# A change to a kernel

A Trainium2 kernel in raw Bass. Each change is traced through the code before it is run; then its result is given, and at the end why.

## The inputs

From the reference program:

~~~python
kernel_name = 'mk_recurrent_d2_jaxref_r8_7746d0'
~~~

The reference program's inputs, by name, type and shape:

~~~text
L0_attn_x: float32 [16, 256, 128]
L0_attn_Wq: float32 [128, 128]
L0_attn_bq: float32 [128]
L0_attn_Wk: float32 [128, 128]
L0_attn_bk: float32 [128]
L0_attn_Wv: float32 [128, 128]
L0_attn_bv: float32 [128]
L0_attn_Wo: float32 [128, 128]
L0_attn_bo: float32 [128]
L0_attn_rel_bias: float32 [16, 257]
L0_ffn_W1: float32 [8, 128, 512]
L0_ffn_b1: float32 [8, 512]
L0_ffn_W2: float32 [8, 512, 128]
L0_ffn_b2: float32 [8, 128]
L0_ffn_gate_W: float32 [128, 8]
L0_ffn_shared_W: float32 [128, 128]
L0_ffn_shared_b: float32 [128]
L0_ffn_gamma: float32 [128]
L0_ffn_beta: float32 [128]
L1_attn_norm_weight: float32 [128]
L1_attn_w_qkv: float32 [384, 128]
L1_attn_temperature: float32 [8, 1, 1]
L1_attn_w_out: float32 [128, 128]
L1_ffn_rW1: float32 [128, 256]
L1_ffn_rb1: float32 [256]
L1_ffn_rW2: float32 [256, 4]
L1_ffn_rb2: float32 [4]
L1_ffn_We1: float32 [4, 128, 512]
L1_ffn_be1: float32 [4, 512]
L1_ffn_We2: float32 [4, 512, 128]
L1_ffn_be2: float32 [4, 128]
~~~

## The kernel

This version passes the check below. Parts that the changes do not touch are left out, as marked.

~~~python
import concourse.bass as bass
from concourse import mybir
from contextlib import ExitStack
import itertools
NB, S, D = 16, 256, 128
P = 128
T = NB * S // P
H0, DK = 16, 8
MAXREL = 128
NREL = 2 * MAXREL + 1
E0, E1, HID = 8, 4, 512
HC = HID // P
H1, DH1 = 8, 16
TS = 256
# ... lines 15 to 20 left out
NWB = 4
# ... lines 22 to 26 left out
TA = T // 2
LEAD = 10
OUT_PARTS = ((0, 12), (12, 19), (19, 25), (25, 29), (29, T))
CHUNKS = (((0, 8), (8, 16), (16, 24), (24, T)), ((0, 12), (12, 19), (19, 25), (25, T)))
GATED = ((0,), (1,), (2,), (3, 4))
MID1, MID2 = 19, 25
# ... lines 33 to 42 stand in the diff
PAIRS = (TOK - TD * P) * TOPK // TS
NBLK = SINGLES + 2 * PAIRS
NJ0, NJ1 = -(-tiles_for(E0, TOK) // NWB) * NWB, SINGLES + PAIRS
LONELY = (9, 13, 17)
SPANS = ((0, 2), (2, 5), (5, 7))
FIRST = (0, TD)
DENSE = (0, NDJ)
# ... lines 50 to 53 left out
assert NFULL <= -(-((MID1 - TD) * P * TOPK - E1 * (TS - 1)) // TS) and LONELY[-1] < NJB
# ... lines 55 to 57 left out
    before = sum(s < j for s in LONELY)
    return before if j in LONELY else SINGLES + j - before
def first_block(j):
    at = place_of(j)
    return at if at < SINGLES else SINGLES + 2 * (at - SINGLES)
# ... lines 63 to 70 left out
NSLOT = max(NJ0, NJ1) * TS
EMPTIES = [-(-n // (P * 4)) for n in (NJ0 * TS, (NBLK + 2) * P)]
# ... lines 73 to 90 left out
class Steps:
# ... lines 92 to 96 left out
    def sync(self):
        at = self.base + self.k
        self.eng.wait_ge(self.sem, at if self.it is None else self.it * self.per + at)
# ... lines 100 to 115 left out
def rotation():
    order, table = [0, 2, 1], [{}, {}]
    for u in range(2):
        for t in range(NPAIR):
            for what in ("scores", "maxima"):
                at = order.pop(1 if (what, t) == ("scores", 0) else 0)
                table[u][what, t] = at
                order.append(at)
# ... lines 124 to 126 left out
LAST_TURN = {at: order for order, at in enumerate(
# ... lines 128 to 132 left out
def staged(stages, lo=0, hi=NB):
    for i in range(lo, hi + max(lag for _, lag in stages)):
        for stage, lag in stages:
            if lo <= i - lag < hi:
                stage(i - lag, (i - lag) % 2, (i - lag) // 2)
# ... lines 138 to 143 left out
def one(ap, at):
    return ap[:, at, :] if isinstance(at, int) else ap[:, bass.ds(at, 1), :].rearrange("p o d -> p (o d)")
# ... lines 146 to 150 left out
def build(nc, x, wpack, vectors, shb, relb, wcat0, wcat1, out):
# ... lines 152 to 159 left out
    with ctx:
# ... lines 161 to 176 left out
        at = 0
# ... lines 178 to 181 left out
        wqk_sb, wv_sb, gate_sb, shw_sb, wo_sb, wqk1_sb, wv1_sb, wo1_sb, rw1_sb, rb1_sb, rw2_sb, cols = parts
# ... lines 183 to 193 left out
        ident = sb("ident", [P, P])
# ... lines 195 to 204 left out
        stats = sb("stats", [P, T, 6])
# ... lines 206 to 211 left out
        lg = sb("lg", [P, T, E0])
# ... lines 213 to 222 left out
        ejf = sb("ejf", [P, NSLOT // TS])
        ejg = sb("ejg", [P, NSLOT // TS])
        shift = sb("shift", [P, T])
        cw = sb("cw", [P, TD * E1])
        widx = sb("widx", [P, NSLOT // TS], i32)
        ridx = sb("ridx", [P, NJ1], i32)
        xT = [sb(f"xT{u}", [P, 2 * P]) for u in range(2)]
# ... lines 230 to 232 left out
        def carve(home=work[:, :], size=13312):
            at = [0]
            def take(n, dt=fp32):
                words = n if dt == fp32 else n // 2
                a = home[:, at[0]:at[0] + words]
                at[0] += words
                assert at[0] <= size, at
# ... lines 240 to 263 left out
        hb = [take(HC * TS).rearrange("p (c s) -> p c s", c=HC) for _ in range(2)]
# ... lines 265 to 268 left out
        xTd = [biasA[:, :, :].rearrange("p h b -> p (h b)").bitcast(fp32)[:, b * S:(b + 1) * S] for b in range(NB // 2)]
        take = carve(biasT[:, :, :].rearrange("p h b -> p (h b)"), H0 * BW)
        cc = [take(D) for _ in range(2)]
        uu = take(NB * D).rearrange("p (b o) -> p b o", b=NB)
        pr = [take(2 * D) for _ in range(2)]
        wqkT = take(2 * D)
        x2 = [take(2 * D).rearrange("p (j d) -> p j d", j=2) for _ in range(2)]
# ... lines 276 to 287 left out
        wide = [ctx.enter_context(nc.psum_tensor(f"wide{i}", [P, 1024], fp32)) for i in range(4)]
        bank = [wide[i // 2][:, i % 2 * 512:(i % 2 + 1) * 512] for i in range(8)]
# ... lines 290 to 296 left out
        s_fill = sem("fills_made")
        s_xgz = [sem(f"xg{l}_emptied") for l in range(2)]
        s_dve, s_pool, s_act = sem("dve_steps"), sem("pool_steps"), sem("act_steps")
        block = ctx.enter_context(nc.Block())
        def gated(b):
            return wide[1 + b % 2 if b < LONE else 1]
        def turned_bank(b):
            return bank[b % 2 if b == 1 or b >= NB // 2 else 0]
        def hidden_bank(b):
            return bank[4 + b % 2 if b >= NB // 2 else 1]
        def logit_rows(h):
# ... lines 308 to 313 stand in the diff
            return {n: sem(f"{phase}{l}_{n}") for n in names}
        PRE = ["xs", "T", "xT", "gs", "lg"]
        KEPT_LOGITS = (2 + NB, 2 + 2)
        pre = [phase_sems("pre", 0, PRE + ["sh", "shb", "shg", "qkv", "qkf", "hi", "v", "split", "pieces", "stored0", "stored1", "stored2"]),
               phase_sems("pre", 1, PRE + ["rh1", "rhs"])]
        ROU = ["lgx", "exped", "A", "cum", "kept", "slots", "routed", "scattered", "tail"]
        rou = [phase_sems("route", l, ROU) for l in range(2)]
        MOE = ["W0", "W1", "W2", "W3", "T", "xT", "up", "gelu", "down", "yb", "y", "ids"]
        s_rows = [sem(f"rows{v}_loaded") for v in range(NWB)]
        s_kept = [sem(f"outputs{v}_stored") for v in range(NWB)]
        moe = [phase_sems("experts", l, MOE) for l in range(2)]
        COM = ["z", "silu", "x1"]
        s_chosen = [sem(f"choices{q}_fetched") for q in range(4)]
        com = [phase_sems("combine", 0, COM + ["stats", "normed"]), phase_sems("combine", 1, COM + ["dense"])]
        s_out = sem("out_stored")
        A0 = phase_sems("attend", 0, ["init", "stk00", "stk01", "stk10", "stk11", "v_sb", "A", "Ared", "mT", "nmT", "M0", "M1", "B", "Sv", "Sa", "Sp", "E", "PV", "oTs",
                                      "To", "on", "Tn", "onT", "wo", "s", "s2"])
        A1 = phase_sems("attend", 1, ["x2", "C", "Cs", "U", "pr", "uu", "nns", "WT", "G", "gk", "GT", "gm", "mx", "exp", "rs", "an", "M", "Ms", "Pm", "Ps", "F", "s"])
# ... lines 332 to 334 left out
        def _(sp):
# ... lines 336 to 425 left out
            for l, nj in enumerate((NJ0, NJ1)):
# ... lines 427 to 444 left out
                def load_weights(j, v):
                    c = place_of(j) if l else j
                    at = widx[0:1, c:c + 1] if isinstance(j, int) else widx[0:1, bass.ds(j, 1)]
# ... lines 448 to 452 left out
                    sp.dma_start(wb[v], wcat[bass.ds(row, P), :]).then_inc(m[f"W{v}"], 16)
# ... lines 454 to 475 left out
                def fetch(q, k):
                    lo, hi = max(CHUNKS[l][q][0], FIRST[l]), CHUNKS[l][q][1]
                    sp.dma_start(yy[:, k, lo:hi, :], yv[:, k, lo:hi, :]).then_inc(s_chosen[q], 16)
# ... lines 479 to 489 left out
                for j in range(LOOPED[0] * NWB if l == 0 else NWB, nj):
# ... lines 491 to 493 left out
                    if l and j == NJB + 3:
                        sp.wait_ge(com[1]["dense"], 1)
# ... lines 496 to 506 left out
                if l == 0:
                    for e in range(E1):
# ... lines 509 to 513 left out
                        sp.dma_start(wb[e], wcat1[e * P:(e + 1) * P, :]).then_inc(moe[1][f"W{e}"], 16)
# ... lines 515 to 522 left out
            for i, (lo, hi) in enumerate(OUT_PARTS):
                sp.wait_ge(com[1]["x1"], i + 1)
                sp.dma_start(ov[:, lo:hi, :], yy[:, 0, lo:hi, :]).then_inc(s_out, 16)
            sp.wait_ge(s_out, 16 * len(OUT_PARTS))
        @block.gpsimd
        def _(pool):
# ... lines 529 to 550 left out
            g.tensor_copy(jidx[:, :], ejm[:, 0:NSLOT // TS].bitcast(i32)).then_inc(s_c, 1)
# ... lines 552 to 564 left out
            g.tensor_copy(identb[:, :], ident[:, :]).then_inc(s_c, 1)
# ... lines 566 to 571 left out
            def add_shared_bias(q):
                rows = sh_sb[:, q * 8:q * 8 + 8, :]
                g.tensor_tensor(rows, rows, mid(shb_bc[:, :], 8), ALU.add).then_inc(pre[0]["shb"], 1)
# ... lines 575 to 595 left out
            def follow_second_attention(n):
                half = T - FIRST[1]
                if n < half and n >= LEAD and n % 2 == 0:
                    pool.wait_ge(A1["nns"], 2 + min(NB, n - LEAD + 2))
                elif n >= half + LEAD and n % 2 == 0:
                    pool.wait_ge(A1["s"], 1 + min(NB, (n - half - LEAD) * 3 // 4 + 1))
# ... lines 602 to 640 left out
            def store_outputs(l, nj):
                m = moe[l]
                def store(j, v, n=2):
# ... lines 644 to 646 left out
                    for s_ in range(n):
                        g.indirect_dma_start(
                            out=yg_dram[l], out_offset=bass.IndirectOffsetOnAxis(ap=yid[v][:, s_:s_ + 1].bitcast(u32), axis=0),
                            in_=yb[v][:, s_, :], in_offset=None).then_inc(s_kept[v], 16)
# ... lines 651 to 669 left out
        def _(pe):
            mm, tr = nc.tensor.matmul, nc.tensor.transpose
            pe.wait_ge(s_c, 11)
            def pre_pe():
                m = pre[0]
                def transposes(b, u, turn):
                    pe.wait_ge(m["xs"], b + 1)
                    pe.wait_ge(m["xT"], b + 1)
# ... lines 678 to 680 left out
                def project(b, u, turn):
# ... lines 682 to 684 left out
                    pe.wait_ge(m["xT"], b + 3)
# ... lines 686 to 704 left out
            def route_pe(l, ne, prefix, total):
                n, lo = (T - FIRST[l]) * ne, FIRST[l] * ne
                pe.wait_ge(rou[l]["A"], 1)
                pe.wait_ge(pre[l]["lg"], KEPT_LOGITS[l])
                mm(prefix[:, 0:n], below[:, :], rt[3][:, lo:lo + n], start=True, stop=True)
                mm(total[:, 0:n], ones[:, :], rt[3][:, lo:lo + n], start=True, stop=True).then_inc(rou[l]["cum"], 1)
# ... lines 711 to 717 left out
            def max_scores(n, u, turn, t, early=None):
                into = early if early is not None else wide[maxima_buffer(n, u, t)]
# ... lines 720 to 737 left out
                last.then_inc(a["A"], 1)
# ... lines 739 to 751 left out
            def exp_scores(b, u, t, ahead=True):
                if t % 4 == 0:
                    pe.wait_ge(a[f"M{t // 4}"], b * 32 + 32)
                at = scores_buffer(u, t, ahead)
# ... lines 756 to 766 left out
                else:
                    pe.wait_ge(a["Ared"], b * NPAIR + (NPAIR - 1 if LAST_TURN[at] == 0 else NPAIR))
                for k in range(2):
                    for e in range(2):
                        last = mm(wide[at][:, (2 * e + k) * S:(2 * e + k + 1) * S], kst[u][pair_rows(e), place(t), k * P:(k + 1) * P],
                                  qst[u][pair_rows(e), place(t), :], start=True, stop=True)
                last.then_inc(a["B"], 1)
            def weigh_values(b, u, gr, parts=(0, 1)):
# ... lines 775 to 780 left out
                for k in parts:
                    for i in range(4):
                        t, e = 2 * gr + i % 2, i // 2
                        h = head(t, e)
                        at = (2 * e + k) * S
                        lo = h % 2 * (DK + 1)
                        last = mm(PO[32 * i:32 * i + VCOLS, 0:S], vaug[u][:, k, h // 2, lo:lo + VCOLS],
                                  scores[t % NSC][:, at:at + S],
# ... lines 789 to 791 left out
            def transpose_outputs(b):
# ... lines 793 to 795 left out
                for q in range(2):
                    for half in range(2):
                        at = (q * 2 + half) * P
                        last = tr(PX[:, at:at + P], oT[:, half, q * P:(q + 1) * P], ident[:, :])
                last.then_inc(a["To"], 1)
            def transpose_back(b):
# ... lines 802 to 804 left out
                for q in range(2):
                    last = tr(PX[:, q * P:(q + 1) * P], on[:, q, :], ident[:, :])
                last.then_inc(a["Tn"], 1)
            def project_out(b):
                pe.wait_ge(a["onT"], b + 1)
                for q in range(2):
                    last = mm(PX[:, q * D:(q + 1) * D], onT[:, q * P:(q + 1) * P], wo_sb[:, :], start=True, stop=True)
# ... lines 812 to 846 left out
            for name in ("xT", "qkf", "v", "lg", "sh"):
# ... lines 848 to 852 left out
            attend(0, 0, 0, back=0)
            attend(1, 1, 1, back=1)
            with pe.Fori(0, NB // 2 - 2) as it:
                attend(it * 2 + 2, 0, it + 1)
                attend(it * 2 + 3, 1, it + 2)
            attend(NB - 2, 0, NB // 2 - 1)
            XT, HP, YP = bank[0:2], (bank[2:4], bank[4:6]), bank[6:8]
            def up_rows(m, j, v, rows, n=2):
                u = v % 2
                pe.wait_ge(m["gelu"], j * 4 + 4)
                for c in range(HC):
                    last = mm(HP[u][c // 2][:, (c % 2) * TS:(c % 2) * TS + n * P], wb[v][:, c * P:(c + 1) * P], rows,
# ... lines 865 to 877 stand in the diff
                m = moe[l]
                def transposes(j, v, fourth, n=2):
                    pe.wait_ge(s_rows[v], fourth * 16 + (TURNS[l] + 1) * 16)
                    pe.wait_ge(m["xT"], j + 1)
                    for s_ in range(n):
                        last = tr(XT[v % 2][:, s_ * P:(s_ + 1) * P], xg[v][:, s_, 0:D], ident[:, :])
                    last.then_inc(m["T"], 1)
                def up(j, v, fourth, n=2):
                    pe.wait_ge(m[f"W{v}"], fourth * 16 + (32 if l else 16))
                    pe.wait_ge(m["xT"], j + 3)
                    up_rows(m, j + DENSE[l], v, xT[v % 2][:, 0:n * P], n)
                def down(j, v, n=2):
                    down_rows(m, j + DENSE[l], v, n)
# ... lines 891 to 905 left out
            def experts(l, nj):
# ... lines 907 to 917 left out
                for lo, hi in ((1, SPANS[0][1]),) + SPANS[1:] if l else ((1, LOOPED[0]),):
                    with pe.Fori(lo, hi) as it:
# ... lines 920 to 932 left out
            def transpose_normalised(b, u=0, turn=0):
                pe.wait_ge(pre[1]["xs"], b + 1)
                pe.wait_ge(pre[1]["xT"], b + 1 if b == 1 or b >= NB // 2 else b + 2)
                for j in range(2):
                    last = tr(turned_bank(b)[:, j * P:(j + 1) * P], one(xn_sb[1], b * 2 + j)[:, 0:D], ident[:, :])
                last.then_inc(pre[1]["T"], 1)
            def router_hidden(b, u, turn=0):
                pe.wait_ge(pre[1]["xT"], b + 3)
                pe.wait_ge(pre[1]["rhs"], b + 1 if b >= NB // 2 else b + 2)
                for c in range(2):
                    last = mm(hidden_bank(b)[:, c * S:(c + 1) * S], rw1_sb[:, c * P:(c + 1) * P], rows_T(b, u),
                              start=True, stop=True)
                last.then_inc(pre[1]["rh1"], 1)
            def router_logits(b, u, turn=0):
                pe.wait_ge(pre[1]["rhs"], b + 3)
                for j in range(2):
                    at = (b * 2 + j) % TA * E1
                    for c in range(2):
                        last = mm(logit_rows(b // (NB // 2))[:, at:at + E1], rh[u][:, c, j * P:(j + 1) * P],
                                  rw2_sb[:, c, :], start=(c == 0), stop=(c == 1))
                last.then_inc(pre[1]["gs"], 1)
            m = moe[1]
            pe.wait_ge(s_wf, 2)
# ... lines 956 to 994 stand in the diff
                pe.wait_ge(a["x2"], b + 1)
                pe.wait_ge(a["Cs"], b + 1)
                for j in range(2):
                    last = mm(bank[u][:, 0:D], x2[u][:, j, :], x2[u][:, j, :], start=(j == 0), stop=(j == 1))
                last.then_inc(a["C"], 1)
# ... lines 1000 to 1011 stand in the diff
                pe.wait_ge(a["gk"], b + 1)
                mm(bank[2 + u][:, 0:D], wqk1_sb[:, D:2 * D], one(uu, b), start=True, stop=True).then_inc(a["G"], 1)
            def transpose_similarity(b, u, turn):
                pe.wait_ge(a["gk"], b + 3)
                pe.wait_ge(a["gm"], b + 1)
                tr(bank[4 + u][:, 0:P], gk[u], ident[:, :]).then_inc(a["GT"], 1)
            def weights_times_out(b, u, turn):
                pe.wait_ge(a["an"], b + 3)
                pe.wait_ge(a["Ms"], b + 1)
                mm(bank[6][:, 0:D], an[u], wo1_sb[:, :], start=True, stop=True).then_inc(a["M"], 1)
            def times_values(b, u, turn):
                pe.wait_ge(a["Ms"], b + 2)
                pe.wait_ge(a["Ps"], b + 1)
                mm(bank[1][:, 0:D], wv1_sb[:, :], ms[u], start=True, stop=True).then_inc(a["Pm"], 1)
            def rows_times_all(b, u, turn):
# ... lines 1027 to 1029 left out
                for j in range(2):
                    last = mm(bank[7 * u][:, j * D:(j + 1) * D], rows_T(b, u)[:, j * P:(j + 1) * P], ps_[u], start=True, stop=True)
                last.then_inc(a["F"], 1)
            pe.wait_ge(m["y"], NDJ + 4)
            staged([(similarity, 0), (transpose_similarity, 1), (weights_times_out, 3), (times_values, 4),
# ... lines 1035 to 1038 left out
        def _(act):
            A = nc.scalar.activation
            act.sem_inc(pre[0]["xT"], 2)
# ... lines 1042 to 1044 left out
            for m in moe:
                act.sem_inc(m["gelu"], 8)
            for n, c in (("Cs", 2), ("Ms", 1), ("Ps", 1)):
                act.sem_inc(A1[n], c)
            act.wait_ge(s_c, 11)
            for u in range(2):
                A(kst[u].rearrange("p t s -> p (t s)"), ones[:, 0:1].broadcast_to([P, H0 // 2 * S]), ACT.Copy).then_inc(s_fill, 1)
            act.wait_ge(s_w0, 16 * NW0)
            A(wqk_dh[:, :].rearrange("p (i d h) -> p i d h", i=2, d=DK),
              wqk_sb.rearrange("p (i h d) -> p i d h", i=2, d=DK), ACT.Copy).then_inc(s_act, 1)
            act.wait_ge(s_wf, 1)
            def pre_act():
                m = pre[0]
                def transposed(b, u, turn):
                    act.wait_ge(m["T"], b + 1)
                    act.wait_ge(m["gs"], b + 1)
                    A(xT[u][:, :], bank[u][:, 0:2 * P], ACT.Copy).then_inc(m["xT"], 1)
                def projected(b, u, turn):
                    act.wait_ge(m["qkv"], b + 1)
                    act.wait_ge(m["split"], b * 2 + 1)
                    A(qkf[u][:, 0, :], bank[6 + u][:, 0:S], ACT.Identity, scale=QSCALE, bias=bqs_c)
                    A(qkf[u][:, 1, :], bank[6 + u][:, S:2 * S], ACT.Identity, bias=bk_c).then_inc(m["qkf"], 1)
# ... lines 1067 to 1071 left out
                    A(pieces[b % NRING][:, 0:6:5, :], qkf[u], ACT.Copy).then_inc(m["hi"], 1)
                def keep_shared(b, u, turn):
                    act.wait_ge(m["v"], b + 3)
                    A(some(sh_sb, b * 2, 2), gated(b)[:, :].rearrange("p (j c) -> p j c", j=2)[:, :, D + E0:VGS], ACT.Copy
# ... lines 1076 to 1080 left out
                    if b >= LONE - 1:
                        keep_shared(b, u, turn)
                staged([(transposed, 1), (shared, 3), (projected, 2), (shared_at_once, 2)])
            def scale_temperature():
# ... lines 1085 to 1091 stand in the diff
                ins.then_inc(pre[1]["xs"], 1)
            def transposed_again(b, u, turn=0):
                act.wait_ge(pre[1]["T"], b + 1)
                A(rows_T(b, u), turned_bank(b)[:, 0:2 * P], ACT.Copy).then_inc(pre[1]["xT"], 1)
            def hidden(b, u, turn=0):
                act.wait_ge(pre[1]["rh1"], b + 3)
                act.wait_ge(pre[1]["gs"], b + 1)
                A(rh[u][:, 0, :], hidden_bank(b)[:, 0:S], ACT.Gelu, bias=rb1_sb[:, 0:1])
                A(rh[u][:, 1, :], hidden_bank(b)[:, S:2 * S], ACT.Gelu, bias=rb1_sb[:, 1:2]).then_inc(pre[1]["rhs"], 1)
            def route_act(l, ne):
                act.wait_ge(rou[l]["lgx"], 1)
                e = rt[0][:, 0:T * ne] if l else tmpa[:, :]
                A(e, e, ACT.Exp).then_inc(rou[l]["exped"], 1)
# ... lines 1105 to 1107 left out
            PO, PX = bank[6], bank[7]
            def fetch_values(n, u):
# ... lines 1110 to 1113 left out
                A(bass.AP(tensor=va.tensor, offset=va.offset, ap=[list(va.ap)[0], [VPITCH, 2 * NPAIR], [VCOLS, 2], [1, DK]]),
                  src.rearrange("p k (m v d) -> p (k m) v d", v=2, d=DK), ACT.Copy).then_inc(a["v_sb"], 1)
            def copy_maxima(n, g):
# ... lines 1117 to 1119 left out
                A(nmaxT[g][0:H0 // 2, :], PX.bitcast(bf16)[0:H0 // 2, 0:S], ACT.Copy).then_inc(a["nmT"], 1)
            def copy_half(b, half, first=False):
# ... lines 1122 to 1124 left out
                A(oT[:, half, :], PO[:, 0:S], ACT.Copy).then_inc(a["oTs"], 1)
            def add_value_bias(b):
                act.wait_ge(a["Tn"], b + 1)
                A(onT, PX[:, 0:2 * P], ACT.Identity, bias=bv_c).then_inc(a["onT"], 1)
            def take_scores(b, u, t, ahead=True):
# ... lines 1130 to 1132 left out
                A(scores[t], wide[scores_buffer(u, t, ahead)][:, :], ACT.Copy).then_inc(a["Sa"], 1)
            def exponentials(b, t):
# ... lines 1135 to 1138 left out
                A(scores[t], scores[t], ACT.Exp).then_inc(a["E"], 1)
# ... lines 1140 to 1175 left out
                attend_act(it * 2 + 3, 1)
            attend_act(NB - 2, 0)
            attend_act(NB - 1, 1, ahead=False)
            exponentials(NB - 1, 7)
            exponentials(NB - 1, 6)
            copy_half(NB - 1, 1)
            add_value_bias(NB - 1)
            def gelus(m, j, v, weights, n=2):
                u = v % 2
                act.wait_ge(m[f"W{v}"], weights)
                act.wait_ge(m["down"], j + 1)
                for c in range(HC):
                    if c % 2 == 0:
                        act.wait_ge(m["up"], j * 2 + (5 + c // 2))
                    bc = HID + HC * D + c
                    A(hb[u][:, c, 0:n * P], bank[2 + 2 * u + c // 2][:, (c % 2) * TS:(c % 2) * TS + n * P], ACT.Gelu,
                      bias=wb[v][:, bc:bc + 1]).then_inc(m["gelu"], 1)
            def experts(l, nj):
                m = moe[l]
                assert DENSE[l] % NWB == 0
                past = DENSE[l] // NWB
                for lo, hi in SPANS if l else ((0, LOOPED[0]),):
                    with act.Fori(past + lo, past + hi) as it:
                        for v in range(NWB):
                            gelus(m, it * NWB + v, v, it * 16 + (32 if l else 16) - 16 * past, blocks_of(l, lo * NWB + v))
                for j in range(LOOPED[l] * NWB, nj):
                    gelus(m, j + DENSE[l], j % NWB, j // NWB * 16 + (32 if l else 16))
                    if l == 0:
                        beside_experts(j)
            def beside_experts(j):
                if j in (NJA + 9, NJA + 10):
                    normalise_gate(j - NJA - 9)
                elif j == NJA + 12:
                    silu(0, 0)
                    silu(0, 1)
                elif j in (NJA + 1, NJA + 2):
                    act.wait_ge(pre[0]["shb"], 4)
# ... lines 1213 to 1219 stand in the diff
            def silu(l, q):
                act.wait_ge(com[l]["z"], q + 1)
                z = yy[:, 0, CHUNKS[l][q][0]:CHUNKS[l][q][1], :]
                A(z, z, ACT.Silu).then_inc(com[l]["silu"], 1)
# ... lines 1224 to 1246 stand in the diff
                act.wait_ge(a["C"], b + 3)
                act.wait_ge(a["U"], b + 1)
# ... lines 1249 to 1258 stand in the diff
                A(at1[u], gm[u], ACT.Exp, bias=nm1[u], accum_out=sm1[u]).then_inc(a["exp"], 1)
            def copy_product(b, u, turn):
                act.wait_ge(a["M"], b + 3)
                act.wait_ge(a["Pm"], b + 1)
                A(ms[u], bank[6][:, 0:D], ACT.Copy).then_inc(a["Ms"], 1)
            def scale_product(b, u, turn):
                act.wait_ge(a["Pm"], b + 3)
                A(ps_[u], bank[1][:, 0:D], ACT.Copy, scale=nw_c).then_inc(a["Ps"], 1)
            staged([(exponents, 2), (copy_product, 3), (scale_product, 4)])
# ... lines 1268 to 1271 left out
        def _(dve):
            V = nc.vector
            st = Steps(dve, s_dve)
            for m in pre:
                dve.sem_inc(m["lg"], 2)
# ... lines 1277 to 1280 left out
            dve.sem_inc(pre[1]["xT"], 2)
            dve.sem_inc(A0["s"], 1)
            dve.sem_inc(A0["To"], 1)
            for m in moe:
                for n, c in (("xT", 2), ("y", 4), ("ids", 2), ("T", 2), ("up", 4), ("down", 2)):
                    dve.sem_inc(m[n], c)
            for n, c in (("pr", 2), ("nns", 2), ("gk", 2), ("gm", 2), ("s", 1), ("U", 2), ("F", 2), ("C", 2), ("uu", 2),
                         ("GT", 2), ("exp", 2), ("M", 2), ("an", 2), ("Pm", 2)):
                dve.sem_inc(A1[n], c)
# ... lines 1290 to 1302 left out
            def take_stats(src, q):
                for t in range(q * 8, q * 8 + 8):
                    st.did(V.bn_stats(stats[:, t, :], src(t)))
            def finish_stats(done=None, lo=0, hi=T):
                st.sync()
                m0, v0, m1, v1 = (stats[:, lo:hi, i] for i in (1, 2, 4, 5))
                va, ta, tb, mn, rs, rr = (x_[:, lo:hi] for x_ in (var, tmpa, tmpb, mean, rstd, rrms))
# ... lines 1310 to 1317 left out
                if done:
                    dve.sem_inc(done, 1)
            def reduce_maxima(n, u, t, early=None):
                into = early if early is not None else wide[maxima_buffer(n, u, t)]
                dve.wait_ge(A0["A"], n * NPAIR + (t + 1))
                if t % 4 == 0 and (not isinstance(n, int) or n):
                    dve.wait_ge(A0["mT"], n * 2 + (t // 4 - 1))
                V.tensor_reduce(nmax[:, :, 2 * place(t):2 * place(t) + 2].rearrange("p c e -> p e c"),
                                into[:, :].rearrange("p (e c k) -> p e c k", e=2, c=2),
                                AX.X, ALU.max, negate=True).then_inc(A0["Ared"], 1)
            def pre_dve(l, ne):
                m = pre[l]
                def split(b, u, turn):
                    ring = pieces[b % NRING]
                    hi, mi, lo = ring[:, 0:6:5, :], ring[:, 1:5:3, :], ring[:, 2:4, :]
                    dve.wait_ge(m["hi"], b + 1)
                    if not isinstance(b, int) or b:
                        dve.wait_ge(m["pieces"], b)
                    V.tensor_tensor(qkr, qkf[u], hi, ALU.subtract).then_inc(m["split"], 1)
# ... lines 1337 to 1340 left out
                def logits(b, u, turn):
                    dve.wait_ge(m["gs"], b + 3)
                    dst = some(lg, b * 2, 2)[:, :, 0:ne]
                    vg = gated(b)[:, :].rearrange("p (j c) -> p j c", j=2)
                    V.tensor_copy(dst, vg[:, :, D:D + E0]).then_inc(m["lg"], 1)
                    V.tensor_copy(some(vall, b * 2, 2), vg[:, :, 0:D]).then_inc(m["v"], 1)
                    if b == NB - 1:
                        dve.wait_ge(m["qkf"], NB + 2)
                        V.memset(bank[6][:, :], 0.0).then_inc(A0["init"], 1)
# ... lines 1350 to 1353 left out
            def router_logits(h):
                lo, hi = h * T // 2, (h + 1) * T // 2
                dve.wait_ge(pre[1]["gs"], 2 + (h + 1) * (NB // 2))
                V.tensor_tensor(lg[:, lo:hi, 0:E1], logit_rows(h).rearrange("p (t e) -> p t e", e=E1),
                                mid(rb2_bc[:, :], T // 2), ALU.add).then_inc(pre[1]["lg"], 1)
# ... lines 1359 to 1366 left out
            def route_shift(l):
                ne = (E0, E1)[l]
                logit = lg[:, :, 0:ne]
                dve.wait_ge(pre[l]["lg"], KEPT_LOGITS[l])
# ... lines 1371 to 1402 left out
            def route_chosen(l):
                n = T * (E0, E1)[l]
                V.tensor_tensor(rt[3][:, 0:n], hot[0][:, 0:n], hot[1][:, 0:n], ALU.add).then_inc(rou[l]["A"], 1)
            def route_weights(l):
# ... lines 1407 to 1411 left out
                else:
                    for k in range(TOPK):
                        st.did(V.tensor_copy(wk[k][:, :], pk[k][:, :]))
                    dve.wait_ge(rou[1]["A"], 1)
# ... lines 1416 to 1435 left out
            def route_half_counts():
                ne = E0
                early, late = slice(0, ne), slice(ne, 2 * ne)
# ... lines 1439 to 1442 left out
            def route_halves():
                ne = E0
                first = by_expert(rt[1], 0)[:, :, 0]
                early, late = slice(0, ne), slice(ne, 2 * ne)
# ... lines 1447 to 1502 left out
            cum, cnt2, ends2, odd, odds, limit, shifts, steps_, key, late = (
# ... lines 1504 to 1562 left out
            lo, hi = S - 1 - MAXREL, S + MAXREL
            V.tensor_copy(ext_sb[:, 0:lo], ext_sb[:, lo:lo + 1].broadcast_to([H0, lo])).then_inc(s_edge, 1)
            V.tensor_copy(ext_sb[:, hi:EXT], ext_sb[:, hi - 1:hi].broadcast_to([H0, EXT - hi])).then_inc(s_edge, 1)
# ... lines 1566 to 1577 left out
            V.tensor_scalar(wqk1_sb[:, :], wqk1_sb[:, :], nw_c, None, ALU.mult).then_inc(s_wf, 1)
# ... lines 1579 to 1666 left out
            def row_copier(l):
                m = moe[l]
                def copy_rows(j, v):
# ... lines 1670 to 1673 left out
                    V.tensor_copy(xT[u][:, 0:n * P], bank[u][:, 0:n * P]).then_inc(m["xT"], 1)
# ... lines 1675 to 1681 left out
            def experts(l, nj):
                m = moe[l]
                copy_rows = row_copier(l)
                def outputs(j, v, fourth):
# ... lines 1686 to 1692 left out
                    at = first_block(j) if l else j * 2
                    V.tensor_tensor(yid[v][:, 0:n], xg[v][:, 0:n, D], some(spare, at, n), ALU.min)
# ... lines 1695 to 1698 left out
                    V.tensor_tensor(y, bank[6 + u][:, 0:n * D].rearrange("p (s d) -> p s d", s=n),
# ... lines 1700 to 1726 left out
            def beside_experts(j):
# ... lines 1728 to 1736 left out
                elif j == NJA + 6:
                    finish_half(0, com[0]["stats"])
                elif j in (NJA + 9, NJA + 10):
                    gamma_beta(j - NJA - 9)
                elif j == NJA + 12:
                    dve.wait_ge(s_bt, 192)
                    add_gated(0)
                    row_stats(0)
                elif j == NJA + 13:
                    add_gated(1)
                    row_stats(1)
                elif j == NJA + 14:
                    finish_half(0, com[0]["x1"])
            def add_choices(l, q):
# ... lines 1751 to 1755 left out
                else:
                    ins.then_inc(com[1]["z"], 1)
            def add_shared(q):
                z = yy[:, 0, q * 8:q * 8 + 8, :]
                dve.wait_ge(pre[0]["shg"], 2)
                st.link(V.scalar_tensor_tensor(z, sh_sb[:, q * 8:q * 8 + 8, :], 0.5, z, ALU.mult, ALU.add))
            def gate_stats(q):
                take_stats(lambda t: yy[:, 0, t, :], q)
# ... lines 1764 to 1770 stand in the diff
            def gamma_beta(q):
                z = yy[:, 0, q * 8:q * 8 + 8, :]
                dve.wait_ge(com[0]["normed"], q + 1)
                st.link(V.tensor_tensor(z, z, mid(gamma_bc[:, :], 8), ALU.mult))
                V.tensor_tensor(z, z, mid(beta_bc[:, :], 8), ALU.add).then_inc(com[0]["z"], 1)
            def add_gated(q):
                z, r_, s_ = (b_[:, q * 8:q * 8 + 8, :] for b_ in (yy[:, 0], xres, s_sb))
                dve.wait_ge(com[0]["silu"], q + 1)
                st.link(V.tensor_tensor(z, z, s_, ALU.mult))
# ... lines 1780 to 1786 stand in the diff
                if e:
                    st.sync()
                for t in range(TD):
                    part = dense_rows(t // 2 * E1 + e)[:, t % 2, :]
# ... lines 1791 to 1796 left out
                if e == E1 - 1:
                    st.sync()
                    dve.sem_inc(com[1]["dense"], 1)
            experts(0, NJ0)
            add_choices(0, 2)
# ... lines 1802 to 1826 stand in the diff
            def scale_rows(b, u, name, used):
                dve.wait_ge(a[used], b + 1)
                for j in range(2):
                    t = b * 2 + j
                    last = V.tensor_scalar(x2[u][:, j, :], xn1[:, t, 0:D], rrms[:, t:t + 1], None, ALU.mult)
                last.then_inc(a[name], 1)
# ... lines 1833 to 1839 stand in the diff
            dve.wait_ge(pre[1]["xs"], 2)
            dve.wait_ge(s_act, 2)
            st.link(V.tensor_tensor(tmpa[:, :], rstd[:, :], rstd[:, :], ALU.mult))
            st.link(V.tensor_tensor(tmpa[:, :], tmpa[:, :], var[:, :], ALU.mult))
            st.link(V.tensor_scalar(var[:, :], tmpa[:, :], 1.0 / D, RMS_EPS, ALU.mult, ALU.add))
            rsqrt(rrms[:, :], var[:, :], tmpa[:, :], tmpb[:, :])
            for b in range(2):
                scale_rows(b, b, "x2", "C")
            router_logits(1)
# ... lines 1849 to 1855 left out
            route_chosen(1)
            route_weights(1)
            route_keep_counts(1, bank[0], bank[1])
            route_sums(1)
# ... lines 1860 to 1870 stand in the diff
                    count_singles()
                elif b == 5:
                    part_pairs()
                elif b == 6:
# ... lines 1875 to 1889 left out
            staged([(next_rows, 0), (products, 2), (keep_norms, 3)])
# ... lines 1891 to 1897 left out
            def scale_by_keys(b, u, turn):
                dve.wait_ge(a["G"], b + 1)
                dve.wait_ge(a["GT"], b + 1)
                V.tensor_scalar(gk[u], bank[2 + u][:, 0:D], inverse_norm(b, 1), None, ALU.mult).then_inc(a["gk"], 1)
            def scale_by_queries(b, u, turn):
                dve.wait_ge(a["GT"], b + 3)
                dve.wait_ge(a["exp"], b + 1)
                V.scalar_tensor_tensor(gm[u], bank[4 + u][:, 0:P], inverse_norm(b, 0), blockm[:, :], ALU.mult,
# ... lines 1906 to 1914 left out
            def keep_result1(b, u, turn):
                dve.wait_ge(a["F"], b + 3)
                for j in range(2):
                    t = 2 * b + j
                    last = V.tensor_scalar(s_sb[:, t, :], bank[7 * u][:, j * D:(j + 1) * D], rrms[:, t:t + 1], None, ALU.mult)
                last.then_inc(a["s"], 1)
            staged([(scale_by_keys, 0), (scale_by_queries, 1), (normalise_weights, 2), (keep_result1, 5)])
            experts(1, NJ1)
            def gate_and_add(q):
                dve.wait_ge(com[1]["silu"], q + 1)
                for i in GATED[q]:
                    lo, hi = OUT_PARTS[i]
                    z, r_, s_ = (b_[:, lo:hi, :] for b_ in (yy[:, 0], xres, s_sb))
                    st.link(V.tensor_tensor(z, z, s_, ALU.mult))
                    V.tensor_tensor(z, r_, z, ALU.add).then_inc(com[1]["x1"], 1)
# ... lines 1930 to 1933 left out
def kernel(**inputs):
# ... lines 1935 to 1938 left out
    i = {k: _np.asarray(v) for k, v in inputs.items()}
# ... lines 1940 to 1971 left out
~~~

## The check

Each version is built for the chip and then run in the instruction-level simulator with its race detector on. The run must end, and the outputs must be finite and agree with the reference within bounds. A version can fail by a data race, a semaphore race, a deadlock, NaN or inf, wrong values, a read of memory that it has not written, or a refusal by the build. The simulator fills memory that was never written with NaN and refuses most reads of bytes that still belong to an earlier tile.

## Change 1, to the kernel above

~~~diff
--- before.py
+++ after.py
@@ -33,10 +33,11 @@
 AHEAD = 3
 LONE = 11
 EARLY = 4
-TURN = {0: 0, 1: 1, 2: 2, 3: 3, 5: 4, 6: 5, 7: 6, 8: 7}
 TD = ND * S // P
 NDJ = ND * E1
-NDA = NDJ - 2
+NDA, NDB = NDJ - 6, NDJ - 3
+LATE_UP, LATE_GELU, LATE_KEPT = ({at + 4 * i: NDB + i for i in range(NDJ - NDB)} for at in (1, 3, 6))
+LATE_DOWN = {at + 3: j for at, j in LATE_UP.items()}
 def tiles_for(experts, tokens):
     return (tokens * TOPK - experts) // TS + experts
 SINGLES = E1 - 1
@@ -308,6 +309,8 @@
             return bank[3][:, 0:TA * E1] if h else bank[0][:, 2 * P:2 * P + TA * E1]
         def dense_rows(j):
             return yy[:, 1, 2 * j:2 * j + 2, :] if j < T // 4 else yy[:, 0, TD + 2 * j - T // 2:TD + 2 * j - T // 2 + 2, :]
+        def dense_half(j):
+            return 2 * D if 2 * E1 <= j < 2 * E1 + 2 else 0
         def rows_T(b, u):
             return xTd[b] if b < NB // 2 else yy[:, 1, 2 * b:2 * b + 2, :].rearrange("p k d -> p (k d)")
         def phase_sems(phase, l, names):
@@ -865,13 +868,13 @@
                               start=True, stop=True)
                     if c % 2:
                         last.then_inc(m["up"], 1)
-            def down_rows(m, j, v, n=2):
+            def down_rows(m, j, v, n=2, at=0, n_kept=None):
                 u = v % 2
                 pe.wait_ge(m["gelu"], j * 4 + 12)
-                pe.wait_ge(m["y"], j + 3)
+                pe.wait_ge(m["y"], j + (3 if n_kept is None else n_kept))
                 for s_ in range(n):
                     for c in range(HC):
-                        last = mm(YP[u][:, s_ * D:(s_ + 1) * D], hb[u][:, c, s_ * P:(s_ + 1) * P],
+                        last = mm(YP[u][:, at + s_ * D:at + (s_ + 1) * D], hb[u][:, c, s_ * P:(s_ + 1) * P],
                                   wb[v][:, HID + c * D:HID + (c + 1) * D], start=(c == 0), stop=(c == HC - 1))
                 last.then_inc(m["down"], 1)
             def tile_steps(l):
@@ -956,39 +959,43 @@
             pe.wait_ge(moe[0]["gelu"], NJ0 * 4 + 8)
             for b in range(ND):
                 transpose_normalised(b)
-            for j in range(NDA):
+            for j in range(NB // 2):
                 v = j % NWB
-                if j < NWB:
-                    pe.wait_ge(m[f"W{v}"], 16)
-                pe.wait_ge(pre[1]["xT"], j // E1 + 3)
-                up_rows(m, j, v, xTd[j // E1])
-                if j in TURN:
-                    b = TURN[j]
-                    pe.wait_ge(pre[1]["xT"], min(b + 2, NB // 2 - 1) + 3)
-                    if b:
-                        router_logits(b - 1, (b - 1) % 2)
-                    router_hidden(b, b % 2)
-                elif j == NDA - 1:
-                    router_logits(NB // 2 - 1, 1)
+                if j < NDA:
+                    if j < NWB:
+                        pe.wait_ge(m[f"W{v}"], 16)
+                    pe.wait_ge(pre[1]["xT"], j // E1 + 3)
+                    up_rows(m, j, v, xTd[j // E1])
+                pe.wait_ge(pre[1]["xT"], min(j + 2, NB // 2 - 1) + 3)
+                if j:
+                    router_logits(j - 1, (j - 1) % 2)
+                router_hidden(j, j % 2)
                 if j == 1:
                     pe.wait_ge(moe[0]["y"], NJ0 + 4)
-                if j:
+                if 0 < j <= NDA:
                     down_rows(m, j - 1, (j - 1) % NWB)
-                if j in TURN and TURN[j] + 3 < NB // 2:
-                    transpose_normalised(TURN[j] + 3)
-            down_rows(m, NDA - 1, (NDA - 1) % NWB)
+                if j + 3 < NB // 2:
+                    transpose_normalised(j + 3)
+            router_logits(NB // 2 - 1, 1)
             pe.wait_ge(m["gelu"], NDA * 4 + 8)
-            pe.wait_ge(pre[1]["lg"], 2 + 1)
-            staged([(transpose_normalised, 1), (router_hidden, 2), (router_logits, 3)], NB // 2, NB)
+            for lo in (NB // 2, NB * 3 // 4):
+                staged([(transpose_normalised, 1), (router_hidden, 2), (router_logits, 3)], lo, lo + NB // 4)
+            def dense_up(j):
+                up_rows(m, j, j % NWB, xTd[j // E1])
+            def dense_down(j):
+                late = j >= 2 * E1
+                down_rows(m, j, j % NWB, at=dense_half(j), n_kept=1 if late else None)
             pe.wait_ge(pre[1]["lg"], 2 + 2)
-            for j in (NDA, NDA + 1):
-                up_rows(m, j, j % NWB, xTd[j // E1])
-            down_rows(m, NDA, NDA % NWB)
+            dense_up(NDA)
+            dense_up(NDA + 1)
             for k in range(2):
-                last = tr(bank[2][:, k * D:(k + 1) * D], wqk1_sb[:, k * D:(k + 1) * D], ident[:, :])
+                last = tr(bank[0][:, 2 * P + k * D:2 * P + (k + 1) * D], wqk1_sb[:, k * D:(k + 1) * D], ident[:, :])
             last.then_inc(A1["WT"], 1)
+            dense_down(NDA)
             route_pe(1, E1, bank[0], bank[1])
-            down_rows(m, NDA + 1, (NDA + 1) % NWB)
+            dense_up(NDA + 2)
+            dense_down(NDA + 1)
+            dense_down(NDA + 2)
             pe.wait_ge(rou[1]["kept"], 1)
             a = A1
             def gram(b, u, turn):
@@ -1000,12 +1007,17 @@
             def gram_times_weights(b, u, turn):
                 pe.wait_ge(a["Cs"], b + 3)
                 pe.wait_ge(a["uu"], b + 1)
-                mm(bank[2 + u][:, 0:D], cc[u], wqk1_sb[:, 0:D], start=True, stop=True)
+                mm(bank[u][:, D:2 * D], cc[u], wqk1_sb[:, 0:D], start=True, stop=True)
                 pe.wait_ge(a["pr"], b + 1)
                 for k in range(2):
-                    last = mm(bank[4 + u][:, k * D:(k + 1) * D], wqk1_sb[:, k * D:(k + 1) * D], cc[u], start=True, stop=True)
+                    last = mm(bank[u][:, (2 + k) * D:(3 + k) * D], wqk1_sb[:, k * D:(k + 1) * D], cc[u], start=True, stop=True)
                 last.then_inc(a["U"], 1)
-            staged([(gram, 1), (gram_times_weights, 2)])
+            def late_pass(b, u, turn):
+                if b in LATE_DOWN:
+                    dense_down(LATE_DOWN[b])
+                if b in LATE_UP:
+                    dense_up(LATE_UP[b])
+            staged([(gram, 1), (gram_times_weights, 2), (late_pass, 0)])
             pe.wait_ge(a["uu"], NB + 2)
             pe.wait_ge(a["nns"], NB + 2)
             def similarity(b, u, turn):
@@ -1085,7 +1097,7 @@
                 act.wait_ge(s_w, 16 * NW)
                 A(et_c, temp_c, ACT.Exp).then_inc(s_act, 1)
             def normalised(b, u=0, turn=0):
-                act.wait_ge(com[0]["x1"], b // (NB // 2) + 1)
+                act.wait_ge(com[0]["x1"], b // 4 if b >= NB // 2 else 1)
                 for t in (2 * b, 2 * b + 1):
                     ins = A(xn_sb[1][:, t, 0:D], xres[:, t, :], ACT.Identity, scale=rstd[:, t:t + 1],
                             bias=shift[:, t:t + 1])
@@ -1213,7 +1225,7 @@
                     rows = sh_sb[:, (j - NJA - 1) * TA:(j - NJA) * TA, :]
                     A(rows, rows, ACT.Gelu).then_inc(pre[0]["shg"], 1)
             def normalise_gate(q):
-                act.wait_ge(com[0]["stats"], q // 2 + 1)
+                act.wait_ge(com[0]["stats"], max(q, 1))
                 for t in range(q * 8, q * 8 + 8):
                     ins = A(yy[:, 0, t, :], yy[:, 0, t, :], ACT.Identity, scale=rstd[:, t:t + 1], bias=shift[:, t:t + 1])
                 ins.then_inc(com[0]["normed"], 1)
@@ -1224,23 +1236,24 @@
             experts(0, NJ0)
             staged([(normalised, 0), (transposed_again, 1)], 0, ND)
             normalised(ND)
-            for j in range(NDA):
-                gelus(moe[1], j, j % NWB, 16)
-                if j in TURN:
-                    b = TURN[j]
-                    hidden(b, b % 2)
-                    if b + 3 < NB // 2:
-                        transposed_again(b + 3, (b + 3) % 2)
-                    if b + 4 < NB // 2:
-                        normalised(b + 4)
-                if j in (4, 5):
-                    normalise_gate(j - 2)
-                elif j == 6:
+            for j in range(NB // 2):
+                if j < NDA:
+                    gelus(moe[1], j, j % NWB, 16)
+                hidden(j, j % 2)
+                if j + 3 < NB // 2:
+                    transposed_again(j + 3, (j + 3) % 2)
+                if j + 4 < NB // 2:
+                    normalised(j + 4)
+                if j == 3:
+                    normalise_gate(2)
+                elif j == 4:
+                    normalise_gate(3)
                     silu(0, 2)
                     silu(0, 3)
-            staged([(normalised, 0), (transposed_again, 1), (hidden, 2)], NB // 2, NB)
+            for lo in (NB // 2, NB * 3 // 4):
+                staged([(normalised, 0), (transposed_again, 1), (hidden, 2)], lo, lo + NB // 4)
             route_act(1, E1)
-            for j in (NDA, NDA + 1):
+            for j in range(NDA, NDB):
                 gelus(moe[1], j, j % NWB, 16)
             a = A1
             def copy_gram(b, u, turn):
@@ -1249,10 +1262,13 @@
                 A(cc[u], bank[u][:, 0:D], ACT.Copy).then_inc(a["Cs"], 1)
             def copy_product_rows(b, u, turn):
                 act.wait_ge(a["U"], b + 3)
-                A(one(uu, b), bank[2 + u][:, 0:D], ACT.Copy).then_inc(a["uu"], 1)
+                A(one(uu, b), bank[u][:, D:2 * D], ACT.Copy).then_inc(a["uu"], 1)
             act.wait_ge(a["WT"], 1)
-            A(wqkT, bank[2][:, 0:2 * D], ACT.Copy)
-            staged([(copy_gram, 1), (copy_product_rows, 2)])
+            A(wqkT, bank[0][:, 2 * P:2 * P + 2 * D], ACT.Copy)
+            def late_gelus(b, u, turn):
+                if b in LATE_GELU:
+                    gelus(moe[1], LATE_GELU[b], LATE_GELU[b] % NWB, 16)
+            staged([(copy_gram, 1), (copy_product_rows, 2), (late_gelus, 0)])
             def exponents(b, u, turn):
                 act.wait_ge(a["mx"], b + 1)
                 act.wait_ge(a["an"], b + 1)
@@ -1764,7 +1780,10 @@
             def row_stats(q):
                 take_stats(lambda t: xres[:, t, :], q)
             def finish_half(h, done):
-                lo, hi = h * T // 2, (h + 1) * T // 2
+                finish_rows(h * T // 2, (h + 1) * T // 2, done)
+            def finish_chunk(q, done):
+                finish_rows(q * 8, q * 8 + 8, done)
+            def finish_rows(lo, hi, done):
                 finish_stats(None, lo, hi)
                 V.scalar_tensor_tensor(shift[:, lo:hi], mean[:, lo:hi], -1.0, rstd[:, lo:hi], ALU.mult, ALU.mult
                                        ).then_inc(done, 1)
@@ -1780,7 +1799,7 @@
                 st.link(V.tensor_tensor(r_, r_, z, ALU.add))
             def keep_dense(j):
                 dve.wait_ge(moe[1]["down"], j + 3)
-                V.tensor_tensor(dense_rows(j), bank[6 + j % 2][:, 0:2 * D].rearrange("p (s d) -> p s d", s=2),
+                V.tensor_tensor(dense_rows(j), bank[6 + j % 2][:, dense_half(j):dense_half(j) + 2 * D].rearrange("p (s d) -> p s d", s=2),
                                 mid(wb[j % NWB][:, WROW - D:WROW], 2), ALU.add).then_inc(moe[1]["y"], 1)
             def weigh_dense(e):
                 dve.wait_ge(moe[1]["y"], NDJ + 4)
@@ -1802,25 +1821,24 @@
             add_shared(2)
             gate_stats(2)
             keep_dense(0)
+            finish_chunk(2, com[0]["stats"])
             add_choices(0, 3)
             add_shared(3)
+            keep_dense(1)
             gate_stats(3)
-            keep_dense(1)
-            finish_half(1, com[0]["stats"])
-            for j in range(2, 5):
-                keep_dense(j)
+            finish_chunk(3, com[0]["stats"])
+            keep_dense(2)
             gamma_beta(2)
+            keep_dense(3)
+            gamma_beta(3)
+            add_gated(2)
+            row_stats(2)
+            finish_chunk(2, com[0]["x1"])
+            keep_dense(4)
+            add_gated(3)
+            row_stats(3)
             keep_dense(5)
-            gamma_beta(3)
-            keep_dense(6)
-            add_gated(2)
-            add_gated(3)
-            row_stats(2)
-            keep_dense(7)
-            row_stats(3)
-            finish_half(1, com[0]["x1"])
-            keep_dense(8)
-            keep_dense(9)
+            finish_chunk(3, com[0]["x1"])
             router_logits(0)
             a = A1
             xn1 = xn_sb[1]
@@ -1833,7 +1851,7 @@
             def products(b, u, turn):
                 dve.wait_ge(a["U"], b + 3)
                 dve.wait_ge(a["nns"], b + 1)
-                V.tensor_tensor(pr[u], bank[4 + u][:, 0:2 * D], wqkT, ALU.mult).then_inc(a["pr"], 1)
+                V.tensor_tensor(pr[u], bank[u][:, 2 * D:4 * D], wqkT, ALU.mult).then_inc(a["pr"], 1)
             def keep_norms(b, u, turn):
                 dve.wait_ge(a["pr"], b + 3)
                 V.reduce_sum(one(nsq, b), pr[u].rearrange("p (k c) -> p k c", k=2), AX.X).then_inc(a["nns"], 1)
@@ -1860,11 +1878,13 @@
             route_blocks()
             route_places_second()
             route_slots(1)
-            keep_dense(NDA)
-            keep_dense(NDA + 1)
+            for j in range(NDA, NDB):
+                keep_dense(j)
             def next_rows(b, u, turn):
                 if b >= 2:
                     scale_rows(b, u, "x2", "C")
+                if b in LATE_KEPT:
+                    keep_dense(LATE_KEPT[b])
                 if b == 3:
                     count_pairs()
                 elif b == 4:
~~~

### Trace

1. Hunks in order.
- Constants: TURN goes. The old key 8, the old `keep_dense` list 0..9 and `NDA = NDJ - 2` give NDJ=12, ND=3, TD=6. So NDA=6, NDB=9, LATE_UP={1:9,5:10,9:11}, LATE_GELU={3:9,7:10,11:11}, LATE_KEPT={6:9,10:10,14:11}, LATE_DOWN={4:9,8:10,12:11}.
- `dense_half`: columns 256.. of bank 6/7 for j=8,9, else 0.
- `down_rows`: new `at` and `n_kept`.
- PE pre-phase: eight turns, six dense tiles; the `lg` wait 2+1 is removed; the second half is split in two; the WT transposes move from bank 2 to bank 0[256:512].
- PE gram stage: U products move from banks 2+u/4+u to bank u; `late_pass` is added.
- ACT: `x1` and `stats` thresholds, loop order, `wqkT` source, `uu` source, late gelus.
- DVE: `finish_rows`/`finish_chunk`, reordered gate work, `keep_dense` column offset, `products` source, late keeps.

2. Do the chunked counts meet? `stats`: first half gives 1, `finish_chunk(2)` gives 2, chunk 3 gives 3. `normalise_gate` waits max(q,1): 1,1,2,3. `x1`: 1, then 2, 3. `normalised(8..11)` waits 2 and (12..15) waits 3. Chunk 2 covers t=16..23, which is b=8..11. The counts fit.

3. Can the first loop deadlock? At ACT j=3, `gelus(3)` waits down>=4, which is down(1) with the two initial counts. PE issues down(1) at j=2, and it waits y>=4, already present. PE j=3 waits xT>=8, copies through b=5, made at ACT j=2. DVE `gamma_beta(2)` waits normed 3, from ACT j=3. ACT j=4 stops in `silu(0, 3)` until `gamma_beta(3)`, which follows keep_dense(3). That needs down(3), issued at PE j=4 after xT>=9 (ACT j=3) and y>=6 (keep 1). None of these needs the blocked ACT. The last trip waits min(9,7)+3=10, met by transposed_again(7) at ACT j=4, which stands before the silus. No cycle.

4. Late tiles. up(9) at PE step 1 waits gelu>=40, initial 8 plus eight tiles, so gelu(7). gelu(9) at ACT step 3 waits down>=10, down(7). down(9) at PE step 4 waits gelu>=48 and y>=10, keep(5). keep(9) at DVE step 6 waits down>=12. The last one, down(11), comes at PE step 12 after gelu step 11, and keep(11) at DVE step 14. All keys are below NB and the counts progress. Hidden halves are free: banks 2..5 are no longer used by U. How SP guards its reload of `wb` is left out.

5. Address overlap in bank u? gram writes 0:128, `uu` product 128:256, pair products 256:512. gtw(b+2) waits `uu`>=b+3 and `pr`>=b+3, which is consumption of b. gram(b+2) waits Cs>=b+3, the copy of b. The WT data in bank 0[256:512] is read by ACT before `copy_gram(0)`, and gtw(0) waits Cs>=3. Columns never clash. In `dense_down`, j=8 takes columns 256:512 while j=6 sits in 0:256, and j=10 waits y>=11, keep(6). Byte-wise this is also clean.

6. `has_written`: a start matmul clears bits over the whole bank. gram, then the three U products, are each closed groups issued in order on PE, and no accumulation stays open across them. Values survive.

7. Bank-level question: do two engines touch one bank at once? The Trainium skill's PSUM page says any two of TensorE, ScalarE and VectorE on one bank × quadrant collide, also at disjoint columns and also read against read. Trace b=2, u=0. PE order: gram(3), gtw(2) with `last.then_inc(a["U"], 1)`, then gram(4) into `bank[u][:, 0:D]` of bank 0. gram(4) waits x2>=5 and Cs>=5. x2(4) comes from `next_rows(4)`, which stands before `products(2)` in the same DVE step. Cs(2) was met before gtw(2). So after gtw(2), PE goes straight on to write bank 0.
Meanwhile U>=5 releases DVE `V.tensor_tensor(pr[u], bank[u][:, 2 * D:4 * D], wqkT, ...)` and ACT `A(one(uu, b), bank[u][:, D:2 * D], ACT.Copy)`. Neither `pr` nor `uu` is waited on by gram(b+2); only gtw(b+2) waits on them. PE write against DVE read, PE write against ACT read, and ACT read against DVE read are all unordered in bank 0. The old banks 2+u and 4+u kept these three apart. The pattern repeats for most b.

8. Dense halves at bank level. down(8) waits y>=9, keep(4) only. keep_dense(6) reads bank 6[0:256] after down>=9, down(6). Neither waits for the other, so PE's write of bank 6 and DVE's read of it are unordered. The routing chain ahead of keep_dense(6) may separate them in time, but no semaphore does.

9. Removed wait `pe.wait_ge(pre[1]["lg"], 2 + 1)`. DVE `router_logits(0)` reads bank 0[256:320]; transposes of b=8,10 write bank 0[0:256] with only x1>=2 behind them, which precedes `router_logits(0)` in DVE order. b=12,14 need x1>=3, still before that read. So this bank pair is unordered too, ACT's copy of bank 0 included. The old wait protected no shared column, only the bank.

10. Does the passing code keep bank discipline? `keep_shared` waits `v` b+3, DVE's read of the same `gated(b)` buffer, before ACT reads other columns. Turned rows in bank 0 wait xT before logits go to its upper columns. These show bank-wide ordering being kept, which the change gives up in three places. A checker that only compares bytes would see none of it.

11. Operands: DVE products read one PSUM input with `wqkT` in SBUF, which is legal. WT plus its copy fit a bank (256 fp32 from column 256). No shape trouble appears.

12. Weighing: counts, byte ranges and values hold. The first bank fault by program order is step 9, by missing order only; the densest is step 7, where one increment releases two readers and PE writes on. The forecast is a data race of the bank-conflict kind. The remaining chance of a pass lies in a detector that judges by bytes alone.

Verdict before the run: it fails with a data race (chance of passing: 39 in 100).

### Result

The version failed with a data race.

~~~text
PsumBankConflict: PSUM bank conflict (core 0): DVE READ(wide0) and the earlier PE WRITE(wide0) both use PSUM bank 0, partitions 0-31, and nothing orders them: the earlier instruction is PE instruction #2780 and engine DVE is only synchronized with PE instructions through #2778.
Prior Instruction I-4775 :  PE Matmult out=[dt.float32@wide0_set+128:[[1024, 128], [1, 128]]] in=[dt.float32@ident_set:[[128, 128], [1, 128]], dt.float32@bufC_set+2210:[[4160, 128], [1, 128]]] start_tensor_calc=True stop_tensor_calc=True is_transpose=True tile_size=(128, 128) tile_position=(0, 0)  update:S[pre1_T]++1
Current Instruction I-8901 : DVE TensorTensor wait:S[pre1_gs]>=10 out=[dt.float32@lg_set:[[256, 128], [8, 16], [1, 4]]] in=[dt.float32@wide0_set+256:[[1024, 128], [1, 64]], dt.float32@vec_set+384:[[388, 128], [0, 16], [1, 4]]] op=AluOpType.add  update:S[pre1_lg]++1
~~~

## Trying a fix

Step 9 found it: PE #2780 transposes row 8 into bank 0, while DVE, ordered only through #2778 (`pre1_gs` at 10), reads logits there. Turned rows need free banks 1 and 2. Steps 7 and 8, and the unguarded `wqkT` read in bank 0, need bank-wide order.

~~~diff
--- before.py
+++ after.py
@@ -303,5 +303,5 @@
             return wide[1 + b % 2 if b < LONE else 1]
         def turned_bank(b):
-            return bank[b % 2 if b == 1 or b >= NB // 2 else 0]
+            return bank[1 + b % 2 if b >= NB // 2 else 1 if b == 1 else 0]
         def hidden_bank(b):
             return bank[4 + b % 2 if b >= NB // 2 else 1]
@@ -984,5 +984,5 @@
                 up_rows(m, j, j % NWB, xTd[j // E1])
             def dense_down(j):
-                late = j >= 2 * E1
+                late = j == 2 * E1
                 down_rows(m, j, j % NWB, at=dense_half(j), n_kept=1 if late else None)
             pe.wait_ge(pre[1]["lg"], 2 + 2)
@@ -1002,4 +1002,6 @@
                 pe.wait_ge(a["x2"], b + 1)
                 pe.wait_ge(a["Cs"], b + 1)
+                pe.wait_ge(a["uu"], b + 1)
+                pe.wait_ge(a["pr"], b + 1)
                 for j in range(2):
                     last = mm(bank[u][:, 0:D], x2[u][:, j, :], x2[u][:, j, :], start=(j == 0), stop=(j == 1))
@@ -1254,4 +1256,6 @@
                 staged([(normalised, 0), (transposed_again, 1), (hidden, 2)], lo, lo + NB // 4)
             route_act(1, E1)
+            act.wait_ge(A1["WT"], 1)
+            A(wqkT, bank[0][:, 2 * P:2 * P + 2 * D], ACT.Copy)
             for j in range(NDA, NDB):
                 gelus(moe[1], j, j % NWB, 16)
@@ -1264,6 +1268,4 @@
                 act.wait_ge(a["U"], b + 3)
                 A(one(uu, b), bank[u][:, D:2 * D], ACT.Copy).then_inc(a["uu"], 1)
-            act.wait_ge(a["WT"], 1)
-            A(wqkT, bank[0][:, 2 * P:2 * P + 2 * D], ACT.Copy)
             def late_gelus(b, u, turn):
                 if b in LATE_GELU:
@@ -1799,5 +1801,5 @@
                 st.link(V.tensor_tensor(r_, r_, z, ALU.add))
             def keep_dense(j):
-                dve.wait_ge(moe[1]["down"], j + 3)
+                dve.wait_ge(moe[1]["down"], (NDB - 1 if j == NDA else j) + 3)
                 V.tensor_tensor(dense_rows(j), bank[6 + j % 2][:, dense_half(j):dense_half(j) + 2 * D].rearrange("p (s d) -> p s d", s=2),
                                 mid(wb[j % NWB][:, WROW - D:WROW], 2), ALU.add).then_inc(moe[1]["y"], 1)
@@ -1851,4 +1853,5 @@
             def products(b, u, turn):
                 dve.wait_ge(a["U"], b + 3)
+                dve.wait_ge(a["uu"], b + 3)
                 dve.wait_ge(a["nns"], b + 1)
                 V.tensor_tensor(pr[u], bank[u][:, 2 * D:4 * D], wqkT, ALU.mult).then_inc(a["pr"], 1)
~~~

Banks 1 and 2 are free once `gelu` reaches 32 and `rhs` 10. `gram` follows both readers of its bank, and `products` follows `uu`. `keep_dense(6)` follows `down(8)`; later downs follow their bank's keep. The `wqkT` copy precedes `gelus(6)`, hence `down(6)` and `route_pe`. The new waits look to earlier work, so no cycle appears. Left-out routing code and weight reloads remain the risk, making a pass likely but not certain. Chance of passing: 77 in 100.

The patched version passed the check.

The run confirms that the reported conflict is gone. The patch cures it by sending the b=8 to 15 transposes to banks 1 and 2, without the deleted wait. No run tested the hunks for steps 7 and 8 or the `wqkT` copy alone. They give up overlap: `gram` waits for both readers, `products` for `uu`, and `keep_dense(6)` for `down(8)`. The patched version was not run on a chip.

## Why change 1 failed

The PSUM page's rule decides the case: two engines may not use one bank and quadrant at the same time, even at disjoint columns. Before the change, `pe.wait_ge(pre[1]["lg"], 2 + 1)` held PE until DVE's `router_logits(0)` had read; change 1 deletes that wait.

A chip can be harmed too: by that page an overlap raises `PSUM_COLLISION` and colliding readers mostly get wrong data. No chip run is shown (not run).

The trace in hindsight. The forecast was right. Step 9 decided it; step 12 rightly put it first.

Two statements are false on recount. Step 7 says that PE goes straight from `gram_times_weights(2)` to the write of bank 0, but `LATE_DOWN[4]` puts `dense_down(9)` between them; its waits order neither reader, so the conflict stands. Step 10's "three places" is at least one short. Step 5 checked only columns for the `wqkT` copy from bank 0. ACT reaches that copy after `route_pe`, because `gelus` of tile 8 needs `dense_up(NDA + 2)`. PE's `gram(0)` then writes bank 0 after waits that do not include the copy: `dense_down(NDA + 2)` needs only the `gelus` of tile 8, and `Cs` starts at 2. DVE's use of bank 0 in `route_keep_counts` looks unordered with the copy too, but that body is left out.

The conflicts of steps 7 and 8 hold on the printed waits, though no run reported them. The patched version orders both, and copies `wqkT` before the `gelus` that `dense_down(NDA)` waits for, ahead of `route_pe`. The failing run settles that the detector judges two engines' accesses to PSUM by bank, not by bytes alone.

To carry over. When a change deletes a semaphore wait or packs more results into one PSUM bank, check every access by another engine to that bank and quadrant, even at disjoint columns, and name the wait or chain of waits that orders each pair.
